# A change to a kernel

A Trainium2 kernel in raw Bass. Each change is traced through the code before it is run; then its result is given, and at the end why.

## The kernel

This version passes the check below. Parts that the changes do not touch are left out, as marked.

~~~python
import concourse.bass as bass
from concourse import mybir
from contextlib import ExitStack
def hyperbolic_gnn_layer(nc, x, src, dst, dist, att_w1, att_b1, att_w2, att_b2,
                         mlp_w1, mlp_b1, mlp_w2, mlp_b2, out):
    fp32 = mybir.dt.float32
    bf16 = mybir.dt.bfloat16
    i32 = mybir.dt.int32
    ALU = mybir.AluOpType
    ACT = mybir.ActivationFunctionType
    AX = mybir.AxisListType
    N, D = x.shape
    E = src.shape[0]
    P = 128
    NP = 125
    NB = N // NP
    EC = E // NP
    PAIR = 2 * P
    TG = 16
    PG = TG // 2
    LAG = 12
    NPAIR = (E + NB * (PAIR - 1)) // PAIR
    NG = -(-NPAIR // PG)
    assert NB * NP == N and EC * NP == E and NG % 2 == 1
    NPAIR = NG * PG
    J = 2 * NPAIR
    EPS = 1e-7
    SELF_MAX = -1.0000001
    MAGIC = 12582912.0
    NQ = -(-NB // 4)
    CHAIN = 11
    CHAIN_A = 6
    SC = 19
    MOVED = 140
    HOT = 4
    assert MOVED % HOT == 0 and (EC - MOVED) % SC == 0
    SCATTERS = (EC - MOVED) // SC
    LOW = 64
    WORD = 4096
    assert N < WORD
    ROOT50 = 50.0 ** 0.5
    sorted_dram = nc.dram_tensor("sorted_edges", (P * J, 2), fp32).ap()
    node_dram = nc.dram_tensor("node_rows", (N, 2 * D), fp32).ap()
    ctx = ExitStack()
    with ctx:
        def sb(name, shape, dt=fp32):
            return ctx.enter_context(nc.sbuf_tensor(name, shape, dt))
        def pb(name, shape, dt=fp32):
            return ctx.enter_context(nc.psum_tensor(name, shape, dt))
        def sem(name):
            return ctx.enter_context(nc.semaphore(name))
        parts = [sb(f"node_part{k}", [P, NB, 2 * D], bf16) for k in range(3)]
# ... lines 53 to 59 left out
        weighted = sb("weighted", [P, 2, 2, P])
# ... lines 61 to 63 left out
        square_out = sb("square_out", [P, 2, D], bf16)
# ... lines 65 to 69 left out
        before = sb("before", [P, P])
# ... lines 71 to 76 left out
        bucket_of = sb("bucket_of", [1, NPAIR + 1], i32)
# ... lines 78 to 84 left out
        small = sb("small", [P, 24, NB])
        counts = sb("counts", [P, NB])
        off = sb("off", [P, 5, NB])
        stats = sb("stats", [P, 2, 6])
        meanvar = sb("meanvar", [P, NB, 2])
        sort = sums[:, :, :].rearrange("p b d -> p (b d)")
        def col(k):
            return sort[0:NP, k * EC:(k + 1) * EC]
        src_i = col(0).bitcast(i32)
        dst_i = col(1).bitcast(i32)
        dist_in = col(2)
        src_f, buck, local, pos, ind, scan, tmp = (col(k) for k in range(3, 10))
        pos_i, lo_i, hi_i, row_i = (col(k).bitcast(i32) for k in (0, 7, 8, 0))
        ones_row = col(14)
        rec_src = sort[0:NP, 10 * EC:12 * EC].rearrange("p (t c) -> p t c", c=2)
        slot_f, tile_f = src_f, tmp
        word_parts = (col(12), col(14), col(13))
        dst_f = col(13)
        dist_terms = (col(4), col(5), col(6))
        rough = col(7).bitcast(bf16)[:, 0:EC]
        flat_recs = recs[:, :, :].rearrange("p j c -> p (j c)")
# ... lines 106 to 112 left out
        xin = tangents[0:NP, :, :, :].rearrange("p a t d -> p (a t) d")[:, 0:NB, :]
# ... lines 114 to 124 left out
        pair_iota = sb("pair_iota", [1, NPAIR])
        pair_acc = sb("pair_acc", [1, NPAIR])
        slot_idx = sb("slot_idx", [P, 2, SC], i32)
        slot_rec = sb("slot_rec", [P, 2, SC, 2])
        def quad_buffers(k):
            flat = parts[k][:, :, :].rearrange("p b d -> p (b d)").bitcast(fp32)
            return [flat[:, i * 1024:(i + 1) * 1024].rearrange("p (c n) -> p c n", c=2) for i in range(2)]
# ... lines 132 to 134 left out
        def quad(q):
            return range(4 * q, min(NB, 4 * q + 4))
        h_ps, z_ps, turn_ps, agg_ps = ([pb(f"{name}_ps{k}", [P, 2 * D]) for k in range(2)]
                                       for name in ("h", "z", "turn", "agg"))
        at_ps = [t[:, 0:P].bitcast(bf16) for t in turn_ps]
        def two(bank):
            return bank[:, :].rearrange("p (k d) -> p k d", k=2)
        s = {}
        for name in (
                "edges_in", "weights_in", "x_in", "mlp_in",
                "consts_ready", "pool_step", "pool_turn", "defaults", "w1_zeroed", "w1c_split", "tails_zero", "table_tails",
                "fill_out", "vec", "counted", "count_ps", "sort_done", "slot_filled",
                "scattered0", "scattered1", "recs_in", "tile_iota",
                "terms_ready", "hots_built", "hots_scaled", "hots_used", "recs_ready", "base_done",
                "var_ready", "std_ready", "h_ready", "sq_setup", "theta_ready", "root_ready",
                "log_arg", "log_ready", "coef_ready", "ht_ps", "ht_sb", "pq_ps", "pf_ready",
                "part0", "rest_ready", "part1", "part2", "q_ready", "h_out", "q_out",
                "buckets_ready", "idx_ready", *(f"gath{j}" for j in range(PG)), "onehots", "at_ready",
                "at_copied", "expanded", "silu_done", "neg_done", "mink_done", "xy_done",
                "u_ready", "sq_done", "dot_done", "w_vec", "w_act", "weighted_ready",
                "agg_summed", "agg_added", "h_back", "x_back", "tail_agg", "self_u", "self_sq",
# ... lines 156 to 158 left out
        def wait(eng, name, value):
            if not (isinstance(value, int) and value <= 0):
                eng.wait_ge(s[name], value)
        block = ctx.enter_context(nc.Block())
        def groups(eng, body):
            for g in range(3):
                body((0, g))
            with eng.Fori(1, (NG - 1) // 2) as i:
                body((i, 1))
                body((i, 2))
        def at(g, per, plus):
            i, o = g
            return per * o + plus if isinstance(i, int) else i * (2 * per) + (per * o + plus)
        def pair(g, j, n):
            return (g[0], g[1] + (j + n) // PG), (j + n) % PG
        def there(g):
            return not (isinstance(g[0], int) and g[1] < 0)
        def pairs_left(per_pair):
            for n in range(LAG):
                per_pair(*pair((0, NG - 1), PG - LAG, n))
        @block.sync
        def _(sp):
            for a, d in ((src, src_i), (dst, dst_i), (dist, dist_in)):
                sp.dma_start(d, a.rearrange("(p t) -> p t", p=NP)).then_inc(s["edges_in"], 16)
            sp.dma_start(xin, x.rearrange("(b l) d -> l b d", l=NP)).then_inc(s["x_in"], 16)
            for half in range(2):
                sp.dma_start(w1[:, :, half * D:(half + 1) * D],
                             att_w1[half * D:(half + 1) * D, :].rearrange("(c p) d -> p c d", p=P)) \
                    .then_inc(s["weights_in"], 16)
            for a, d in ((att_w1[2 * D:2 * D + 1, :], w1c), (att_b1[None, :], b1row),
                         (att_w2.rearrange("d o -> o d"), w2row), (mlp_b2[None, :], mb2row)):
                sp.dma_start(d[:, :], a.broadcast_to((P, D))).then_inc(s["weights_in"], 16)
            for c in range(2):
                sp.dma_start(mb1col[:, c:c + 1], mlp_b1[c * P:(c + 1) * P][:, None]).then_inc(s["weights_in"], 16)
            sp.dma_start(b2col[:, :], att_b2[None, :].broadcast_to((P, 1))).then_inc(s["weights_in"], 16)
            sp.wait_ge(s["defaults"], 1)
            sp.dma_start(sorted_dram.rearrange("(p j) c -> p (j c)", p=P),
                         flat_recs[:, 0:2 * J]).then_inc(s["fill_out"], 16)
            sp.wait_ge(s["tails_zero"], 1)
            sp.wait_ge(s["w1c_split"], 1)
            for k in range(3):
                sp.dma_start(parts[k][NP:P, :, D:2 * D],
                             w1c_parts[NP:P, k, None, :].broadcast_to((P - NP, NB, D))).then_inc(s["table_tails"], 16)
            rows = node_dram.rearrange("(b l) d -> l b d", l=NP)
            sp.wait_ge(s["h_ready"], 1)
            sp.dma_start(rows[:, :, 0:D], h).then_inc(s["h_out"], 16)
            sp.wait_ge(s["q_ready"], NB)
            sp.dma_start(rows[:, :, D:2 * D], xin).then_inc(s["q_out"], 16)
            sp.wait_ge(s["scattered0"], 16 * SC * ((SCATTERS + 1) // 2))
            sp.wait_ge(s["scattered1"], 16 * SC * (SCATTERS // 2))
            sp.wait_ge(s["hots_built"], 4 * MOVED)
            sp.wait_ge(s["hots_scaled"], 4 * MOVED)
            sp.dma_start(raw.rearrange("p j c -> p (j c)"),
                         sorted_dram.rearrange("(p j) c -> p (j c)", p=P)).then_inc(s["recs_in"], 16)
            sp.wait_ge(s["expanded"], NPAIR)
            sp.wait_ge(s["u_ready"], J)
            sp.dma_start(h, rows[:, :, 0:D]).then_inc(s["h_back"], 16)
            for a, d in ((mlp_w1, mw1), (mlp_w2, mw2)):
                sp.dma_start(d, a.rearrange("(c p) d -> p c d", p=P)).then_inc(s["mlp_in"], 16)
            sp.wait_ge(s["agg_summed"], NPAIR)
            sp.wait_ge(s["sq_done"], J)
            sp.dma_start(xin, x.rearrange("(b l) d -> l b d", l=NP)).then_inc(s["x_back"], 16)
            sp.wait_ge(s["out_ready"], 1)
            sp.dma_start(out.rearrange("(b l) d -> l b d", l=NP), xin).then_inc(s["out_done"], 16)
            sp.wait_ge(s["out_done"], 16)
        @block.gpsimd
        def _(pool):
            n = [0]
            def step(ins):
                n[0] += 1
                ins.then_inc(s["pool_step"], 1)
                pool.wait_ge(s["pool_step"], n[0])
            g = nc.gpsimd
            step(g.memset(recs[:, :, :], 0.0))
            pool.nop().then_inc(s["defaults"], 1)
            step(g.memset(ones[:, :], 1.0))
            step(g.affine_select(out=ident[:, :], in_=ones[:, :], compare_op=ALU.is_equal, fill=0.0, base=0,
# ... lines 236 to 241 left out
            step(g.iota(iota_f[:, :], pattern=[[1, P]], base=0, channel_multiplier=0,
                        allow_small_or_imprecise_dtypes=True))
            step(g.tensor_copy(iota_b[:, :], iota_f[:, :]))
            pool.nop().then_inc(s["consts_ready"], 1)
            pool.wait_ge(s["weights_in"], 16 * 9)
            g.memset(w1[0:1, 0, :], 0.0).then_inc(s["w1_zeroed"], 1)
            for k in range(3):
                step(g.memset(parts[k][96:P, :, :], 0.0))
            pool.nop().then_inc(s["tails_zero"], 1)
            pool.wait_ge(s["sort_done"], 1)
            pool.wait_ge(s["fill_out"], 16)
            g.iota(tile_iota, pattern=[[1, J]], base=0, channel_multiplier=0,
                   allow_small_or_imprecise_dtypes=True).then_inc(s["tile_iota"], 1)
            def scatter(i, slot, first_use, count):
                base = i * (2 * SC) + slot * SC
                if not first_use:
                    pool.wait_ge(s[f"scattered{slot}"], count * (16 * SC))
                g.tensor_copy(slot_idx[0:NP, slot, :], row_i[:, bass.ds(base, SC)]).then_inc(s["slot_filled"], 1)
                g.tensor_copy(slot_rec[0:NP, slot, :, :], rec_src[:, bass.ds(base, SC), :]).then_inc(s["slot_filled"], 1)
                pool.wait_ge(s["slot_filled"], i * 4 + 2 * slot + 2)
                pool.nop().then_inc(s["pool_turn"], 1)
                for c in range(SC):
                    g.indirect_dma_start(sorted_dram,
                                         bass.IndirectOffsetOnAxis(ap=slot_idx[0:NP, slot, c:c + 1], axis=0),
                                         slot_rec[0:NP, slot, c, :], None).then_inc(s[f"scattered{slot}"], 16)
# ... lines 267 to 280 left out
            def gather(gr):
                for j in range(PG):
                    wait(pool, "expanded", at(gr, PG, j + 1 - PG))
                    wait(pool, "u_ready", at(gr, TG, 2 * j + 2 - TG))
                    g.tensor_copy(idx_now[:, j, :], dst_of[:, bass.ds(at(gr, TG, 2 * j), 2)]) \
                        .then_inc(s["idx_ready"], 1)
                    pool.wait_ge(s["idx_ready"], at(gr, PG, j + 1))
                    pool.nop().then_inc(s["pool_turn"], 1)
                    for k in range(2):
                        g.indirect_dma_start(gathered[:, j, k, :], None, node_dram,
                                             bass.IndirectOffsetOnAxis(ap=idx_now[:, j, k:k + 1], axis=0)) \
                            .then_inc(s[f"gath{j}"], 16)
            groups(pool, gather)
        @block.tensor
        def _(pe):
            t = nc.tensor
            pe.wait_ge(s["consts_ready"], 1)
            pe.wait_ge(s["counted"], 1)
            t.matmul(agg_ps[0][0:NP, 0:NB], before[0:NP, 0:NP], counts[0:NP, :], start=True, stop=True)
            t.matmul(agg_ps[1][:, 0:NB], ones[0:NP, :], counts[0:NP, :], start=True, stop=True).then_inc(s["count_ps"], 1)
            pe.wait_ge(s["weights_in"], 16 * 9)
            pe.wait_ge(s["h_ready"], 1)
            pe.wait_ge(s["w1_zeroed"], 1)
            def turn(b):
                wait(pe, "ht_sb", b - 1)
                for c in range(2):
                    last = t.transpose(turn_ps[b % 2][:, c * NP:(c + 1) * NP], h[:, b, c * P:(c + 1) * P],
                                       ident[0:NP, 0:NP])
                last.then_inc(s["ht_ps"], 1)
            def move_column(c, slot, first=False, last=False):
                pe.wait_ge(s["hots_built"], c * 4 + 4)
                pe.wait_ge(s["hots_scaled"], c * 4 + 4)
                for k in range(6):
                    ins = t.matmul(agg_ps[k // 3][:, 0:J], slot_val[0:NP, slot, k, :], tile_hot[0:NP, slot, :],
                                   start=(first and k % 3 == 0), stop=(last and k % 3 == 2))
                ins.then_inc(s["hots_used"], 1)
            turn(0)
            for b in range(NB):
# ... lines 319 to 332 left out
                    move_column(i * HOT + slot, slot)
            for slot in range(HOT):
                move_column(MOVED - HOT + slot, slot, last=(slot == HOT - 1))
            bucket = [t.alloc_register(f"pe_bucket{j}") for j in range(2)]
            pe.wait_ge(s["buckets_ready"], 1)
            pe.wait_ge(s["part2"], NB)
            pe.wait_ge(s["table_tails"], 48)
            pe.wait_ge(s["sq_setup"], NB)
            def turn_onehots(gr, j):
                slot, ring = j % 2, (gr[1] % 2) * TG + 2 * j
                wait(pe, "onehots", at(gr, 3 * PG, 3 * j + 3))
                wait(pe, "at_copied", at(gr, PG, j - 1))
                for k in range(2):
                    last = t.transpose(at_ps[slot][:, k * P:(k + 1) * P], onehot[:, ring + k, :], ident_b[:, :])
                last.then_inc(s["at_ready"], 1)
            def load_bucket(gr, j):
                t.reg_load(bucket[j % 2], bucket_of[0:1, bass.ds(at(gr, PG, j), 1)])
# ... lines 350 to 365 left out
            def add_up(gr, j):
                if not there(gr):
                    return
                slot, par = j % 2, gr[1] % 2
                wait(pe, "weighted_ready", at(gr, TG, 2 * j + 2))
                wait(pe, "agg_added", at(gr, PG, j + 1))
                for k in range(2):
                    last = t.matmul(agg_ps[slot][0:NP, 0:D], weighted[:, slot, k, 0:NP],
                                    tangents[:, par, 2 * j + k, :], start=(k == 0), stop=(k == 1))
                last.then_inc(s["agg_summed"], 1)
            def pe_group(gr):
                for j in range(PG):
                    expand(gr, j)
                    turn_onehots(*pair(gr, j, 2))
                    load_bucket(*pair(gr, j, 1))
                    add_up(*pair(gr, j, -LAG))
# ... lines 382 to 388 left out
            def turn_sums(q):
                wait(pe, "t_sb", 2 * q)
                for c in range(2):
                    for n, b in enumerate(quad(q)):
                        last = t.transpose(turn_ps[c][:, n * NP:(n + 1) * NP], sums[0:NP, b, c * P:(c + 1) * P],
                                           ident[0:NP, 0:NP])
                last.then_inc(s["t_ps"], 1)
# ... lines 396 to 411 left out
                        last = t.matmul(agg_ps[b % 2][0:NP, 0:D], hidT[q % 2][:, f, n * NP:(n + 1) * NP],
                                        mw2[:, f, :], start=(f == 0), stop=(f == 1))
                    last.then_inc(s["m2_ps"], 1)
        @block.scalar
        def _(act):
            a = nc.scalar
            act.wait_ge(s["var_ready"], 1)
            a.activation(small[0:NP, 1, :], small[0:NP, 0, :], ACT.Sqrt).then_inc(s["std_ready"], 1)
            act.wait_ge(s["h_ready"], 1)
            act.wait_ge(s["base_done"], 1)
            for b in range(NB):
                wait(act, "sq_setup", b - 1)
                a.activation(square_out[0:NP, b % 2, 0:D - 1], h[:, b, 1:D], ACT.Square,
                             accum_out=small[0:NP, 2, b:b + 1]).then_inc(s["sq_setup"], 1)
            act.wait_ge(s["theta_ready"], 1)
            act.wait_ge(s["sq_setup"], NB)
            a.activation(small[0:NP, 6, :], small[0:NP, 5, :], ACT.Sqrt).then_inc(s["root_ready"], 1)
            a.activation(small[0:NP, 7, :], small[0:NP, 2, :], ACT.Sqrt).then_inc(s["root_ready"], 1)
            act.wait_ge(s["log_arg"], 1)
            a.activation(small[0:NP, 9, :], small[0:NP, 8, :], ACT.Ln).then_inc(s["log_ready"], 1)
            act.wait_ge(s["coef_ready"], 1)
            act.wait_ge(s["tails_zero"], 1)
            def scale_column(c, slot, first_use=False):
                if not first_use:
                    act.wait_ge(s["hots_used"], c + (1 - HOT))
                act.wait_ge(s["hots_built"], c * 4 + 1)
                for k in range(2, 6):
                    part = (*word_parts, *dist_terms)[k]
                    a.activation(slot_val[0:NP, slot, k, :], slot_hot[0:NP, slot, :], ACT.Copy,
                                 scale=part[:, bass.ds(c + (EC - MOVED), 1)]).then_inc(s["hots_scaled"], 1)
            def copy_turn(b):
                act.wait_ge(s["ht_ps"], b + 1)
                wait(act, "pq_ps", b - 1)
                a.activation(hT[:, b % 2, 0:2 * NP], turn_ps[b % 2][:, 0:2 * NP], ACT.Copy).then_inc(s["ht_sb"], 1)
            def second_part(b):
                act.wait_ge(s["rest_ready"], 2 * b + 2)
                a.activation(parts[1][0:NP, b, :].rearrange("p (a d) -> p a d", a=2), rest[0:NP, :, :], ACT.Copy) \
                    .then_inc(s["part1"], 1)
# ... lines 450 to 469 left out
            def copy_turned(gr, j):
                slot = j % 2
                wait(act, "at_ready", at(gr, PG, j + 1))
                wait(act, "expanded", at(gr, PG, j - 1))
                a.activation(onehot_t[:, slot, :, :].rearrange("p k e -> p (k e)"), at_ps[slot], ACT.Copy) \
                    .then_inc(s["at_copied"], 1)
            def hidden_layer(gr, j):
                slot = j % 2
                wait(act, "expanded", at(gr, PG, j + 1))
                wait(act, "dot_done", at(gr, TG, 2 * j - 2))
                a.activation(hidden[:, slot, :, :], two(z_ps[slot]), ACT.Silu) \
                    .then_inc(s["silu_done"], 1)
            def square_tangents(gr, j):
                if not there(gr):
                    return
                par = gr[1] % 2
                for k in range(2):
                    wait(act, "u_ready", at(gr, TG, 2 * j + k + 1))
                    wait(act, "sq_done", at(gr, TG, 2 * j + k - 1))
                    a.activation(square_out[:, k, 0:D - 1], tangents[:, par, 2 * j + k, 1:D], ACT.Square,
                                 accum_out=uu[:, par, 2 * j + k:2 * j + k + 1]).then_inc(s["sq_done"], 1)
# ... lines 491 to 507 left out
            def weigh_onehots(gr, j):
                if not there(gr):
                    return
                slot, par = j % 2, gr[1] % 2
                wait(act, "w_vec", at(gr, CHAIN, CHAIN))
                wait(act, "agg_summed", at(gr, PG, j - 1))
                for k in range(2):
                    a.activation(weighted[:, slot, k, 0:NP], onehot[:, par * TG + 2 * j + k, 0:NP], ACT.Copy,
                                 scale=weight[:, par, 2 * j + k:2 * j + k + 1]).then_inc(s["weighted_ready"], 1)
            def act_group(gr):
                for j in range(PG):
                    weigh_onehots(*pair(gr, j, -LAG))
                    hidden_layer(gr, j)
                    copy_turned(*pair(gr, j, 2))
                    square_tangents(*pair(gr, j, -1))
                    if j == 2:
                        roots((gr[0], gr[1] - 1))
# ... lines 525 to 536 left out
            def say(o, i, f, scale=1.0):
                n_said[0] += 1
                act.wait_ge(s["tail_ask"], n_said[0])
                a.activation(small[0:NP, o, :], small[0:NP, i, :], f, scale=scale).then_inc(s["tail_say"], 1)
# ... lines 541 to 563 left out
            for b in range(NB):
                act.wait_ge(s["y_ready"], b + 1)
                act.wait_ge(s["y_sq"], b) if b else None
                a.activation(square_out[0:NP, 1, 0:D - 1], sums[0:NP, b, 1:D], ACT.Square,
                             accum_out=small[0:NP, 13, b:b + 1]).then_inc(s["y_sq"], 1)
            say(15, 14, ACT.Sqrt)
        @block.vector
        def _(dve):
            v = nc.vector
            n = [0]
            def step(ins):
                n[0] += 1
                ins.then_inc(s["vec"], 1)
                dve.wait_ge(s["vec"], n[0])
            def sm(k, rows=NP):
                return small[0:rows, k, :]
            dve.wait_ge(s["edges_in"], 48)
            step(v.tensor_copy(src_f, src_i))
            step(v.tensor_scalar(buck, src_f, 1.0 / NP, 0.5 / NP - 0.5, ALU.mult, ALU.add))
            step(v.tensor_scalar(buck, buck, MAGIC, None, ALU.add))
            step(v.tensor_scalar(buck, buck, -MAGIC, None, ALU.add))
            step(v.scalar_tensor_tensor(local, buck, -float(NP), src_f, ALU.mult, ALU.add))
            for b in range(NB):
                step(v.tensor_scalar(ind, buck, float(b), None, ALU.is_equal, ALU.add,
                                     accum_out=counts[0:NP, b:b + 1]))
            dve.nop().then_inc(s["counted"], 1)
            step(v.memset(ones_row, 1.0))
            step(v.tensor_copy(dst_f, dst_i))
            step(v.tensor_scalar(word_parts[0], local, float(WORD), float(WORD), ALU.mult, ALU.add))
            step(v.tensor_tensor(rec_src[:, :, 0], word_parts[0], dst_f, ALU.add))
            step(v.tensor_copy(rec_src[:, :, 1], dist_in))
            dve.wait_ge(s["consts_ready"], 1)
            dve.wait_ge(s["count_ps"], 1)
            step(v.tensor_scalar(off[:, 0, :], agg_ps[1][:, 0:NB], 1.0 / PAIR, (PAIR - 1.0) / PAIR - 0.498,
# ... lines 598 to 600 left out
            step(v.tensor_tensor_scan(off[:, 1, :], ones[:, 0:NB], off[:, 0, :], 0.0, ALU.mult, ALU.add))
            step(v.tensor_tensor(off[:, 2, :], off[:, 1, :], off[:, 0, :], ALU.subtract))
            step(v.scalar_tensor_tensor(off[0:NP, 3, :], off[0:NP, 2, :], float(PAIR), agg_ps[0][0:NP, 0:NB],
                                        ALU.mult, ALU.add))
            step(v.tensor_scalar(off[0:NP, 4, :], off[0:NP, 3, :], -1.0, None, ALU.add))
            dve.nop().then_inc(s["base_done"], 1)
            for b in range(NB):
                step(v.tensor_scalar(ind, buck, float(b), None, ALU.is_equal))
                step(v.tensor_tensor_scan(scan, ones_row, ind, off[0:NP, 4, b:b + 1], ALU.mult, ALU.add))
                if b == 0:
                    step(v.tensor_tensor(pos, ind, scan, ALU.mult))
                else:
                    step(v.tensor_tensor(tmp, ind, scan, ALU.mult))
                    step(v.tensor_tensor(pos, pos, tmp, ALU.add))
            step(v.tensor_copy(pos_i, pos))
            step(v.tensor_scalar(lo_i, pos_i, P - 1, None, ALU.bitwise_and))
            step(v.tensor_scalar(hi_i, pos_i, P.bit_length() - 1, None, ALU.logical_shift_right))
            step(v.tensor_copy(src_f, lo_i))
            step(v.tensor_copy(tmp, hi_i))
            step(v.scalar_tensor_tensor(pos, src_f, float(J), tmp, ALU.mult, ALU.add))
            step(v.tensor_copy(row_i, pos))
            dve.nop().then_inc(s["sort_done"], 1)
            step(v.memset(pair_acc[:, :], 0.0))
            for b in range(NB - 1):
                step(v.scalar_tensor_tensor(pair_acc[:, :], pair_iota[:, :], off[0:1, 1, b:b + 1], pair_acc[:, :],
                                            ALU.is_ge, ALU.add))
            step(v.tensor_copy(bucket_of[:, 0:NPAIR], pair_acc[:, :]))
            step(v.memset(bucket_of[:, NPAIR:NPAIR + 1], 0))
            dve.nop().then_inc(s["buckets_ready"], 1)
            dve.wait_ge(s["weights_in"], 16 * 9)
            step(v.tensor_scalar(nb2col[:, :], b2col[:, :], -1.0, None, ALU.mult))
            step(v.tensor_copy(w1c_parts[:, 0, :], w1c[:, :]))
            step(v.tensor_tensor(w1c[:, :], w1c[:, :], w1c_parts[:, 0, :], ALU.subtract))
            step(v.tensor_copy(w1c_parts[:, 1, :], w1c[:, :]))
            step(v.tensor_tensor(w1c_parts[:, 2, :], w1c[:, :], w1c_parts[:, 1, :], ALU.subtract))
            dve.nop().then_inc(s["w1c_split"], 1)
            dve.wait_ge(s["x_in"], 16)
            for b in range(NB):
                step(v.bn_stats(stats[0:NP, b % 2, :], xin[:, b, :]))
                step(v.bn_aggr(meanvar[0:NP, b, :], stats[0:NP, b % 2, :]))
            step(v.tensor_scalar(sm(0), meanvar[0:NP, :, 1], 1e-5, None, ALU.add))
            dve.nop().then_inc(s["var_ready"], 1)
            dve.wait_ge(s["std_ready"], 1)
            step(v.reciprocal(sm(3), sm(1)))
            for b in range(NB):
                step(v.tensor_scalar(h[:, b, :], xin[:, b, :], meanvar[0:NP, b, 0:1], small[0:NP, 3, b:b + 1],
                                     ALU.subtract, ALU.mult))
            step(v.tensor_scalar(h, h, 0.0, None, ALU.max))
            dve.nop().then_inc(s["h_ready"], 1)
            step(v.tensor_scalar(sm(3), h[:, :, 0], 1.0 + EPS, None, ALU.max))
            step(v.tensor_scalar(sm(4), sm(3), -1.0, None, ALU.add))
            step(v.scalar_tensor_tensor(sm(5), sm(3), 1.0, sm(4), ALU.add, ALU.mult))
            dve.nop().then_inc(s["theta_ready"], 1)
            dve.wait_ge(s["root_ready"], 2)
            step(v.tensor_tensor(sm(8), sm(6), sm(3), ALU.add))
            dve.nop().then_inc(s["log_arg"], 1)
            step(v.tensor_scalar(sm(7), sm(7), 1e-15, None, ALU.max))
            step(v.reciprocal(sm(10), sm(7)))
            dve.wait_ge(s["log_ready"], 1)
            step(v.tensor_tensor(sm(11), sm(9), sm(10), ALU.mult))
            dve.nop().then_inc(s["coef_ready"], 1)
            step(v.tensor_tensor(sm(12), h[:, :, 0], h[:, :, 0], ALU.mult))
            step(v.tensor_tensor(sm(12), sm(2), sm(12), ALU.subtract))
# ... lines 664 to 676 left out
            def build_column(c, slot, first_use=False):
                here = bass.ds(c + (EC - MOVED), 1)
                if not first_use:
                    dve.wait_ge(s["hots_used"], c + (1 - HOT))
                v.tensor_scalar(slot_hot[0:NP, slot, :], iota_b[0:NP, :], slot_f[:, here], None,
                                ALU.is_equal).then_inc(s["hots_built"], 1)
                v.tensor_scalar(tile_hot[0:NP, slot, :], tile_iota[0:NP, :], tile_f[:, here], None,
                                ALU.is_equal).then_inc(s["hots_built"], 1)
                for k in range(2):
                    v.tensor_scalar(slot_val[0:NP, slot, k, :], iota_b[0:NP, :], slot_f[:, here],
                                    word_parts[k][:, here], ALU.is_equal, ALU.mult).then_inc(s["hots_built"], 1)
            dve.wait_ge(s["tails_zero"], 1)
            dve.wait_ge(s["table_tails"], 48)
            def third_part(b):
                dve.wait_ge(s["part1"], b + 1)
                v.tensor_tensor(parts[2][0:NP, b, :].rearrange("p (a d) -> p a d", a=2), rest[0:NP, :, :],
                                parts[1][0:NP, b, :].rearrange("p (a d) -> p a d", a=2),
                                ALU.subtract).then_inc(s["part2"], 1)
            for b in range(NB):
                if b:
# ... lines 697 to 703 left out
                    .then_inc(s["rest_ready"], 1)
                dve.wait_ge(s["part0"], 2 * b + 2)
                v.tensor_tensor(rest[0:NP, 1, :], pf[0:NP, b % 2, :], parts[0][0:NP, b, D:2 * D], ALU.subtract) \
                    .then_inc(s["rest_ready"], 1)
            third_part(NB - 1)
            dve.wait_ge(s["part2"], NB)
            for slot in range(HOT):
                build_column(slot, slot, first_use=True)
            with dve.Fori(1, MOVED // HOT) as i:
                for slot in range(HOT):
                    build_column(i * HOT + slot, slot)
            dve.wait_ge(s["recs_in"], 16)
            dve.wait_ge(s["hots_used"], MOVED)
            step(v.tensor_tensor(word, raw[:, :, 0], agg_ps[0][:, 0:J], ALU.add))
            step(v.tensor_copy(word_i, word))
            step(v.tensor_scalar(recs[:, 0:J, 1].bitcast(i32), word_i, WORD - 1, None, ALU.bitwise_and))
            step(v.tensor_scalar(high_i, word_i, WORD.bit_length() - 1, None, ALU.logical_shift_right))
            step(v.tensor_copy(recs[:, 0:J, 0], high_i))
            step(v.memset(recs[:, J:, :], 0.0))
            dve.nop().then_inc(s["recs_ready"], 1)
            step(v.tensor_scalar(recs[:, :, 0], recs[:, :, 0], -1.0, None, ALU.add))
            step(v.tensor_tensor(recs[:, 0:J, 2], raw[:, :, 1], agg_ps[1][:, 0:J], ALU.add))
# ... lines 726 to 729 left out
            step(v.tensor_tensor(dist_parts[:, :, 2], rest_d, dist_parts[:, :, 1], ALU.subtract))
            dve.nop().then_inc(s["agg_added"], 1)
            dve.nop().then_inc(s["agg_added"], 1)
            bucket = [v.alloc_register(f"dve_bucket{j}") for j in range(2)]
            def build_onehot(gr, j, k):
                ring = (gr[1] % 2) * TG + 2 * j
                wait(dve, "weighted_ready", at(gr, TG, 2 * j + 2 - 2 * TG))
                v.tensor_scalar(onehot[:, ring + k, 0:NP], iota_b[:, 0:NP],
                                recs[:, bass.ds(at(gr, TG, 2 * j + k), 1), 0], None,
                                ALU.is_equal).then_inc(s["onehots"], 1)
            def build_distance(gr, j):
                ring = (gr[1] % 2) * TG + 2 * j
                v.tensor_copy(onehot[:, ring:ring + 2, NP:P], dist_parts[:, bass.ds(at(gr, TG, 2 * j), 2), :]) \
                    .then_inc(s["onehots"], 1)
            def attention_dot(gr, j, k):
                if not there(gr):
                    return
                slot, par = j % 2, gr[1] % 2
                wait(dve, "silu_done", at(gr, PG, j + 1))
                wait(dve, "dot_done", at(gr, TG, 2 * j + k - 1))
                v.tensor_tensor_reduce(out=dot_out[:, k, :], in0=hidden[:, slot, k, :], in1=w2row[:, :],
                                       scale=1.0, scalar=0.0, op0=ALU.mult, op1=ALU.add,
                                       accum_out=logit[:, par, 2 * j + k:2 * j + k + 1]) \
                    .then_inc(s["dot_done"], 1)
            def load_bucket(gr, j):
                if there(gr):
                    v.reg_load(bucket[j % 2], bucket_of[0:1, bass.ds(at(gr, PG, j), 1)])
            def add_sums(gr, j):
                if not there(gr):
                    return
                b = v.snap(bucket[j % 2])
                wait(dve, "agg_summed", at(gr, PG, j + 1))
                wait(dve, "agg_added", at(gr, PG, j + 2))
                v.tensor_tensor(sums[0:NP, bass.ds(b, 1), :], agg_ps[j % 2][0:NP, None, 0:D],
                                sums[0:NP, bass.ds(b, 1), :], ALU.add).then_inc(s["agg_added"], 1)
# ... lines 765 to 790 left out
            def chain(gr, n, ins):
                ins.then_inc(s["w_vec"], 1)
                wait(dve, "w_vec", at(gr, CHAIN, n))
# ... lines 794 to 821 left out
            def vec_group(gr):
                for j in range(PG):
                    vec_pair(gr, j)
                    add_sums(*pair(gr, j, -LAG - 1))
                    load_bucket(*pair(gr, j, -LAG))
                    if j < 4:
                        to_weights((gr[0], gr[1] - 1), j)
# ... lines 829 to 838 left out
            def last_sums(gr, j):
                load_bucket(gr, j)
                add_sums(gr, j)
# ... lines 842 to 858 left out
            def ask():
                asked[0] += 1
                dve.nop().then_inc(s["tail_ask"], 1)
                dve.wait_ge(s["tail_say"], asked[0])
# ... lines 863 to 927 left out
_INS = ["x", "src", "dst", "edge_weight1", "L0_gnn_att_w1", "L0_gnn_att_b1", "L0_gnn_att_w2", "L0_gnn_att_b2",
        "L0_gnn_mlp_w1", "L0_gnn_mlp_b1", "L0_gnn_mlp_w2", "L0_gnn_mlp_b2"]
def kernel(**inputs):
# ... lines 931 to 936 left out
    for name in _INS:
# ... lines 938 to 941 left out
        args.append(nc.dram_tensor(f"in_{name}_dram", a.shape, _mybir.dt.from_np(a.dtype), kind="ExternalInput").ap())
    shape = inputs["x"].shape
    args.append(nc.dram_tensor("out_0_dram", shape, _mybir.dt.from_np(_np.dtype("float32")),
# ... lines 945 to 949 left out
~~~

## The check

Each version is built for the chip and then run in the instruction-level simulator with its race detector on. The run must end, and the outputs must be finite and agree with the reference within bounds. A version can fail by a data race, a semaphore race, a deadlock, NaN or inf, wrong values, a read of memory that it has not written, or a refusal by the build. The simulator fills memory that was never written with NaN and refuses most reads of bytes that still belong to an earlier tile.

## Change 1, to the kernel above

~~~diff
--- before.py
+++ after.py
@@ -93,7 +93,11 @@
         src_i = col(0).bitcast(i32)
         dst_i = col(1).bitcast(i32)
         dist_in = col(2)
-        src_f, buck, local, pos, ind, scan, tmp = (col(k) for k in range(3, 10))
+        src_f, buck, local, pos = (col(k) for k in range(3, 7))
+        tmp = col(9)
+        scans = (col(7), col(8), weighted[0:NP, :, :, :].rearrange("p a k m -> p (a k m)")[:, 0:EC])
+        picks = (col(9), col(0))
+        inds = [parts[0][0:NP, :, :].rearrange("p b d -> p (b d)")[:, b * EC:(b + 1) * EC] for b in range(NB)]
         pos_i, lo_i, hi_i, row_i = (col(k).bitcast(i32) for k in (0, 7, 8, 0))
         ones_row = col(14)
         rec_src = sort[0:NP, 10 * EC:12 * EC].rearrange("p (t c) -> p t c", c=2)
@@ -142,11 +146,11 @@
         s = {}
         for name in (
                 "edges_in", "weights_in", "x_in", "mlp_in",
-                "consts_ready", "pool_step", "pool_turn", "defaults", "w1_zeroed", "w1c_split", "tails_zero", "table_tails",
+                "consts_ready", "pool_step", "pool_turn", "defaults", "w1_zeroed", "w1c_split", "table_zeros", "table_tails",
                 "fill_out", "vec", "counted", "count_ps", "sort_done", "slot_filled",
                 "scattered0", "scattered1", "recs_in", "tile_iota",
                 "terms_ready", "hots_built", "hots_scaled", "hots_used", "recs_ready", "base_done",
-                "var_ready", "std_ready", "h_ready", "sq_setup", "theta_ready", "root_ready",
+                "x_summed", "x_squared", "x_centred", "var_ready", "std_ready", "rstd_ready", "h_ready", "sq_setup", "theta_ready", "root_ready",
                 "log_arg", "log_ready", "coef_ready", "ht_ps", "ht_sb", "pq_ps", "pf_ready",
                 "part0", "rest_ready", "part1", "part2", "q_ready", "h_out", "q_out",
                 "buckets_ready", "idx_ready", *(f"gath{j}" for j in range(PG)), "onehots", "at_ready",
@@ -194,13 +198,16 @@
             sp.wait_ge(s["defaults"], 1)
             sp.dma_start(sorted_dram.rearrange("(p j) c -> p (j c)", p=P),
                          flat_recs[:, 0:2 * J]).then_inc(s["fill_out"], 16)
-            sp.wait_ge(s["tails_zero"], 1)
+            for k in range(3):
+                sp.dma_start(parts[k][NP:P, :, 0:D],
+                             flat_recs[NP:P, None, J * 3:J * 3 + D // 2].bitcast(bf16).broadcast_to((P - NP, NB, D))) \
+                    .then_inc(s["table_zeros"], 16)
             sp.wait_ge(s["w1c_split"], 1)
             for k in range(3):
                 sp.dma_start(parts[k][NP:P, :, D:2 * D],
                              w1c_parts[NP:P, k, None, :].broadcast_to((P - NP, NB, D))).then_inc(s["table_tails"], 16)
             rows = node_dram.rearrange("(b l) d -> l b d", l=NP)
-            sp.wait_ge(s["h_ready"], 1)
+            sp.wait_ge(s["h_ready"], NB)
             sp.dma_start(rows[:, :, 0:D], h).then_inc(s["h_out"], 16)
             sp.wait_ge(s["q_ready"], NB)
             sp.dma_start(rows[:, :, D:2 * D], xin).then_inc(s["q_out"], 16)
@@ -245,11 +252,9 @@
             pool.nop().then_inc(s["consts_ready"], 1)
             pool.wait_ge(s["weights_in"], 16 * 9)
             g.memset(w1[0:1, 0, :], 0.0).then_inc(s["w1_zeroed"], 1)
-            for k in range(3):
-                step(g.memset(parts[k][96:P, :, :], 0.0))
-            pool.nop().then_inc(s["tails_zero"], 1)
             pool.wait_ge(s["sort_done"], 1)
             pool.wait_ge(s["fill_out"], 16)
+            pool.wait_ge(s["table_zeros"], 48)
             g.iota(tile_iota, pattern=[[1, J]], base=0, channel_multiplier=0,
                    allow_small_or_imprecise_dtypes=True).then_inc(s["tile_iota"], 1)
             def scatter(i, slot, first_use, count):
@@ -299,7 +304,7 @@
             t.matmul(agg_ps[0][0:NP, 0:NB], before[0:NP, 0:NP], counts[0:NP, :], start=True, stop=True)
             t.matmul(agg_ps[1][:, 0:NB], ones[0:NP, :], counts[0:NP, :], start=True, stop=True).then_inc(s["count_ps"], 1)
             pe.wait_ge(s["weights_in"], 16 * 9)
-            pe.wait_ge(s["h_ready"], 1)
+            pe.wait_ge(s["h_ready"], NB)
             pe.wait_ge(s["w1_zeroed"], 1)
             def turn(b):
                 wait(pe, "ht_sb", b - 1)
@@ -336,6 +341,7 @@
             bucket = [t.alloc_register(f"pe_bucket{j}") for j in range(2)]
             pe.wait_ge(s["buckets_ready"], 1)
             pe.wait_ge(s["part2"], NB)
+            pe.wait_ge(s["table_zeros"], 48)
             pe.wait_ge(s["table_tails"], 48)
             pe.wait_ge(s["sq_setup"], NB)
             def turn_onehots(gr, j):
@@ -415,11 +421,32 @@
         @block.scalar
         def _(act):
             a = nc.scalar
+            act.wait_ge(s["x_in"], 16)
+            for b in range(NB):
+                wait(act, "x_summed", b - 1)
+                a.activation(square_out[0:NP, b % 2, :], xin[:, b, :], ACT.Copy,
+                             accum_out=small[0:NP, 13, b:b + 1]).then_inc(s["x_summed"], 1)
+            act.wait_ge(s["x_summed"], NB)
+            a.activation(small[0:NP, 14, :], small[0:NP, 13, :], ACT.Copy, scale=-1.0 / D) \
+                .then_inc(s["x_summed"], 1)
+            act.wait_ge(s["x_summed"], NB + 1)
+            for b in range(NB):
+                wait(act, "x_squared", b - 1)
+                a.activation(square_out[0:NP, b % 2, :], xin[:, b, :], ACT.Square, bias=small[0:NP, 14, b:b + 1],
+                             accum_out=small[0:NP, 0, b:b + 1]).then_inc(s["x_squared"], 1)
             act.wait_ge(s["var_ready"], 1)
             a.activation(small[0:NP, 1, :], small[0:NP, 0, :], ACT.Sqrt).then_inc(s["std_ready"], 1)
-            act.wait_ge(s["h_ready"], 1)
-            act.wait_ge(s["base_done"], 1)
-            for b in range(NB):
+            for b in range(NB):
+                wait(act, "x_squared", NB if b == 0 else 0)
+                a.activation(xin[:, b, :], xin[:, b, :], ACT.Identity, bias=small[0:NP, 14, b:b + 1]) \
+                    .then_inc(s["x_centred"], 1)
+            act.wait_ge(s["rstd_ready"], 1)
+            for b in range(NB):
+                act.wait_ge(s["x_centred"], b + 1)
+                a.activation(h[:, b, :], xin[:, b, :], ACT.Relu, scale=small[0:NP, 3, b:b + 1]) \
+                    .then_inc(s["h_ready"], 1)
+            for b in range(NB):
+                act.wait_ge(s["h_ready"], b + 1)
                 wait(act, "sq_setup", b - 1)
                 a.activation(square_out[0:NP, b % 2, 0:D - 1], h[:, b, 1:D], ACT.Square,
                              accum_out=small[0:NP, 2, b:b + 1]).then_inc(s["sq_setup"], 1)
@@ -430,7 +457,7 @@
             act.wait_ge(s["log_arg"], 1)
             a.activation(small[0:NP, 9, :], small[0:NP, 8, :], ACT.Ln).then_inc(s["log_ready"], 1)
             act.wait_ge(s["coef_ready"], 1)
-            act.wait_ge(s["tails_zero"], 1)
+            act.wait_ge(s["sort_done"], 1)
             def scale_column(c, slot, first_use=False):
                 if not first_use:
                     act.wait_ge(s["hots_used"], c + (1 - HOT))
@@ -575,6 +602,10 @@
                 n[0] += 1
                 ins.then_inc(s["vec"], 1)
                 dve.wait_ge(s["vec"], n[0])
+            def mark(ins):
+                n[0] += 1
+                ins.then_inc(s["vec"], 1)
+                return n[0]
             def sm(k, rows=NP):
                 return small[0:rows, k, :]
             dve.wait_ge(s["edges_in"], 48)
@@ -584,8 +615,9 @@
             step(v.tensor_scalar(buck, buck, -MAGIC, None, ALU.add))
             step(v.scalar_tensor_tensor(local, buck, -float(NP), src_f, ALU.mult, ALU.add))
             for b in range(NB):
-                step(v.tensor_scalar(ind, buck, float(b), None, ALU.is_equal, ALU.add,
+                mark(v.tensor_scalar(inds[b], buck, float(b), None, ALU.is_equal, ALU.add,
                                      accum_out=counts[0:NP, b:b + 1]))
+            dve.wait_ge(s["vec"], n[0])
             dve.nop().then_inc(s["counted"], 1)
             step(v.memset(ones_row, 1.0))
             step(v.tensor_copy(dst_f, dst_i))
@@ -604,14 +636,26 @@
                                         ALU.mult, ALU.add))
             step(v.tensor_scalar(off[0:NP, 4, :], off[0:NP, 3, :], -1.0, None, ALU.add))
             dve.nop().then_inc(s["base_done"], 1)
-            for b in range(NB):
-                step(v.tensor_scalar(ind, buck, float(b), None, ALU.is_equal))
-                step(v.tensor_tensor_scan(scan, ones_row, ind, off[0:NP, 4, b:b + 1], ALU.mult, ALU.add))
-                if b == 0:
-                    step(v.tensor_tensor(pos, ind, scan, ALU.mult))
-                else:
-                    step(v.tensor_tensor(tmp, ind, scan, ALU.mult))
-                    step(v.tensor_tensor(pos, pos, tmp, ALU.add))
+            def rank(b):
+                return mark(v.tensor_tensor_scan(scans[b % 3], ones_row, inds[b], off[0:NP, 4, b:b + 1],
+                                                 ALU.mult, ALU.add))
+            ranked, picked = rank(0), 0
+            for b in range(NB + 1):
+                ranks, ranked = ranked, rank(b + 1) if b + 1 < NB else 0
+                if b:
+                    dve.wait_ge(s["vec"], picked)
+                if b > 1:
+                    mark(v.tensor_tensor(pos, pos, picks[(b - 1) % 2], ALU.add))
+                if b < NB:
+                    dve.wait_ge(s["vec"], ranks)
+                    picked = mark(v.tensor_tensor(pos if b == 0 else picks[b % 2], inds[b], scans[b % 3], ALU.mult))
+                if b == NB - 8:
+                    dve.wait_ge(s["x_squared"], NB)
+                    v.tensor_scalar(sm(0), sm(0), 1.0 / D, 1e-5, ALU.mult, ALU.add).then_inc(s["var_ready"], 1)
+                if b == NB - 4:
+                    dve.wait_ge(s["std_ready"], 1)
+                    v.reciprocal(sm(3), sm(1)).then_inc(s["rstd_ready"], 1)
+            dve.wait_ge(s["vec"], n[0])
             step(v.tensor_copy(pos_i, pos))
             step(v.tensor_scalar(lo_i, pos_i, P - 1, None, ALU.bitwise_and))
             step(v.tensor_scalar(hi_i, pos_i, P.bit_length() - 1, None, ALU.logical_shift_right))
@@ -620,13 +664,6 @@
             step(v.scalar_tensor_tensor(pos, src_f, float(J), tmp, ALU.mult, ALU.add))
             step(v.tensor_copy(row_i, pos))
             dve.nop().then_inc(s["sort_done"], 1)
-            step(v.memset(pair_acc[:, :], 0.0))
-            for b in range(NB - 1):
-                step(v.scalar_tensor_tensor(pair_acc[:, :], pair_iota[:, :], off[0:1, 1, b:b + 1], pair_acc[:, :],
-                                            ALU.is_ge, ALU.add))
-            step(v.tensor_copy(bucket_of[:, 0:NPAIR], pair_acc[:, :]))
-            step(v.memset(bucket_of[:, NPAIR:NPAIR + 1], 0))
-            dve.nop().then_inc(s["buckets_ready"], 1)
             dve.wait_ge(s["weights_in"], 16 * 9)
             step(v.tensor_scalar(nb2col[:, :], b2col[:, :], -1.0, None, ALU.mult))
             step(v.tensor_copy(w1c_parts[:, 0, :], w1c[:, :]))
@@ -634,19 +671,7 @@
             step(v.tensor_copy(w1c_parts[:, 1, :], w1c[:, :]))
             step(v.tensor_tensor(w1c_parts[:, 2, :], w1c[:, :], w1c_parts[:, 1, :], ALU.subtract))
             dve.nop().then_inc(s["w1c_split"], 1)
-            dve.wait_ge(s["x_in"], 16)
-            for b in range(NB):
-                step(v.bn_stats(stats[0:NP, b % 2, :], xin[:, b, :]))
-                step(v.bn_aggr(meanvar[0:NP, b, :], stats[0:NP, b % 2, :]))
-            step(v.tensor_scalar(sm(0), meanvar[0:NP, :, 1], 1e-5, None, ALU.add))
-            dve.nop().then_inc(s["var_ready"], 1)
-            dve.wait_ge(s["std_ready"], 1)
-            step(v.reciprocal(sm(3), sm(1)))
-            for b in range(NB):
-                step(v.tensor_scalar(h[:, b, :], xin[:, b, :], meanvar[0:NP, b, 0:1], small[0:NP, 3, b:b + 1],
-                                     ALU.subtract, ALU.mult))
-            step(v.tensor_scalar(h, h, 0.0, None, ALU.max))
-            dve.nop().then_inc(s["h_ready"], 1)
+            dve.wait_ge(s["h_ready"], NB)
             step(v.tensor_scalar(sm(3), h[:, :, 0], 1.0 + EPS, None, ALU.max))
             step(v.tensor_scalar(sm(4), sm(3), -1.0, None, ALU.add))
             step(v.scalar_tensor_tensor(sm(5), sm(3), 1.0, sm(4), ALU.add, ALU.mult))
@@ -685,8 +710,6 @@
                 for k in range(2):
                     v.tensor_scalar(slot_val[0:NP, slot, k, :], iota_b[0:NP, :], slot_f[:, here],
                                     word_parts[k][:, here], ALU.is_equal, ALU.mult).then_inc(s["hots_built"], 1)
-            dve.wait_ge(s["tails_zero"], 1)
-            dve.wait_ge(s["table_tails"], 48)
             def third_part(b):
                 dve.wait_ge(s["part1"], b + 1)
                 v.tensor_tensor(parts[2][0:NP, b, :].rearrange("p (a d) -> p a d", a=2), rest[0:NP, :, :],
@@ -707,11 +730,19 @@
                     .then_inc(s["rest_ready"], 1)
             third_part(NB - 1)
             dve.wait_ge(s["part2"], NB)
+            dve.wait_ge(s["table_tails"], 48)
             for slot in range(HOT):
                 build_column(slot, slot, first_use=True)
             with dve.Fori(1, MOVED // HOT) as i:
                 for slot in range(HOT):
                     build_column(i * HOT + slot, slot)
+            step(v.memset(pair_acc[:, :], 0.0))
+            for b in range(NB - 1):
+                step(v.scalar_tensor_tensor(pair_acc[:, :], pair_iota[:, :], off[0:1, 1, b:b + 1], pair_acc[:, :],
+                                            ALU.is_ge, ALU.add))
+            step(v.tensor_copy(bucket_of[:, 0:NPAIR], pair_acc[:, :]))
+            step(v.memset(bucket_of[:, NPAIR:NPAIR + 1], 0))
+            dve.nop().then_inc(s["buckets_ready"], 1)
             dve.wait_ge(s["recs_in"], 16)
             dve.wait_ge(s["hots_used"], MOVED)
             step(v.tensor_tensor(word, raw[:, :, 0], agg_ps[0][:, 0:J], ALU.add))
~~~

### Trace

1. The hunks in order.
 - Views: `scans` (columns 7, 8 and a view of `weighted`), `picks` (columns 9 and 0), `inds` (bf16 slices of `parts[0]`, rows 0:NP). `ind` and `scan` go.
 - Semaphores: `tails_zero` becomes `table_zeros`; `x_summed`, `x_squared`, `x_centred` and `rstd_ready` are new.
 - Sync: three DMAs put zeros into `parts[k][NP:P, :, 0:D]`, read from `flat_recs`; the `h_ready` wait becomes NB.
 - Pool: the memsets of `parts[k][96:P]` go; a wait for `table_zeros` 48 comes before the iota.
 - PE: `h_ready` NB, and `table_zeros` 48 before the pair work.
 - ScalarE: mean, variance, centring and Relu move here (`small` rows 13, 14, 0; `xin`, `h`, `square_out`); `base_done` goes, and `sort_done` replaces `tails_zero`.
 - VectorE: `mark`, a software-pipelined ranking, two statistics instructions inside that loop, no bn_stats; the `bucket_of` block and the `table_tails` wait move later.

2. Do `inds` get written before use, and do they meet another writer? `mark(v.tensor_scalar(inds[b], ...accum_out=counts[0:NP, b:b + 1]))` writes slice b for each b. The 0/1 values are exact in bf16. Each trip has its own slice and its own `counts` column, so missing waits between trips expose nothing; `dve.wait_ge(s["vec"], n[0])` precedes the `counted` nop. The zero and tail DMAs touch rows 125 to 127, the slices rows 0 to 124. The old memset began at row 96 and would have overlapped; it is removed. ScalarE's later table writes come after `coef_ready` and `sort_done`, both later in VectorE's waited chain than the last read of `inds`.

3. Ranking, first trips. Before the loop rank(0) writes `scans[0]`.
 - b=0: rank(1) writes `scans[1]`; VectorE waits rank(0), then `pos` = inds[0]*scans[0].
 - b=1: rank(2) writes `scans[2]`, then a wait for product 0, a wait for rank(1), and product 1 into `picks[1]`.
 - b=2: rank(3) rewrites `scans[0]`. Its reader was product 0, waited for at b=1. Then a wait for product 1, `pos += picks[1]`, a wait for rank(2), and product 2 into `picks[0]`.
 - b=3: rank(4) rewrites `scans[1]`, whose reader, product 1, was waited for at b=2. The wait for product 2 also covers the addition of b=2, which has a lower count.

4. Middle and last trips. At b, product b rewrites `picks[b % 2]`, last read by the addition issued at b-1 (it adds product b-2). That addition's count is below `picked` of b-1, for which trip b waits first. At b=NB-1 no rank is issued, and `ranks` holds rank(NB-1). At b=NB, `ranks` is 0 and unused; the wait for product NB-1 precedes its addition, and `dve.wait_ge(s["vec"], n[0])` precedes `pos_i`. All increments of `vec` come from one engine, whose queue the Trainium skill (PSUM page) calls strict FIFO.

5. Are the scratch columns free? Column 0 was `src_i`, consumed by the first copy into `src_f`. Column 9 is `tmp`, rewritten only after the ranking by `tensor_copy(tmp, hi_i)`. Columns 7 and 8 become `lo_i` and `hi_i` afterwards. `weighted` holds 2*2*128 = 512 fp32 per partition; its printed ScalarE writes come in the pair loop, after `recs_ready`-era work. EC must not exceed 512; its value is not printed. `sort` holds 15 columns of EC within NB*D.

6. ScalarE statistics. `x_in` 16 guards the first read of `xin`. Trip b reuses slot b%2 of `square_out` after `x_summed` reaches b-1, which covers trip b-2. `x_summed` NB guards row 13; NB+1 guards row 14 = -sum/D. Square with that bias accumulates the squared deviations in row 0. The Trainium skill (activation tables page) has the accumulator add the fp32 results, so bf16 scratch output loses no precision in the sums.

7. Can the exchange deadlock? VectorE at b=NB-8 waits `x_squared` NB, which needs only `x_in`. It then signals `var_ready`; ScalarE takes Sqrt and signals `std_ready`; at b=NB-4 VectorE waits that and signals `rstd_ready`. ScalarE's centring, behind that Sqrt, waits further only for its own `x_squared`, and Relu needs `rstd_ready` and its own `x_centred`. No edge runs back. Neither plain statistics instruction disturbs `vec`.

8. Are the values and lifetimes right? Identity adds -mean in place, and Relu with a positive per-row scale equals max(0, (x-mean)*rstd). `sm(3)` is overwritten by VectorE only after `h_ready` NB, after every Relu read it. `xin` is refilled later only behind results that depend on `h_ready`. Could `h` overlay a live sort column now that it is written earlier? Column 3 and columns 12 to 14 are read long after `h` in both versions, so `h` is not in `sums`. Its definition is left out.

9. Does dropping `base_done` open PSUM or `off`? `h_ready` now comes from ScalarE, but Relu waits `rstd_ready`, which VectorE issues after its waited reads of `agg_ps`. PE's next work therefore remains behind those reads.

10. Zero DMAs. The source is `flat_recs[NP:P, None, J * 3:J * 3 + D // 2]`, zero since the recs memset that `defaults` follows. D//2 fp32 become D bf16, which matches the destination. Columns from J*3 lie beyond the `2 * J` fill. Whether `recs` reaches J*3 + D//2 is not shown; `recs[:, J:, :]` shows only that a tail exists. Overwriting is guarded: the pool's iota waits 48, and VectorE's writes of `recs[:, 0:J, 1]`, `recs[:, 0:J, 0]` and `recs[:, 0:J, 2]` come after `recs_in`, which follows the scatters, which follow that wait. The count is the full total of three DMAs.

11. Tables read by PE: rows 0:NP behind `part2`, rows NP:P halves behind `table_zeros` 48 and `table_tails` 48. Every byte is written. The moved `table_tails` wait still precedes `build_column`; ScalarE's `scale_column` follows through `hots_built`. The part writes are in 0:NP, disjoint from the DMA rows.

12. Bucket block. It now follows the Fori; `step` waits on `vec`, which the loop body never touches, so the static counts hold. PE waits `buckets_ready` after its column moves, while VectorE needs nothing from beyond those moves before signalling. `off` and `pair_iota` are their own tensors. No cycle.

13. expand, kernel, roots, to_weights, vec_pair and several overlay definitions are left out. No printed line gives a fault. The riskiest new access is the reuse of `scans` and `picks` without a wait per instruction, closed by `dve.wait_ge(s["vec"], picked)`; the extent of `flat_recs` stays a residual doubt that would be a build refusal or bounds fault. The forecast is a pass.

Verdict before the run: it passes the check (chance of passing: 76 in 100).

### Result

The version passed the check.

## Why change 1 passed

A near version failed with a semaphore race:

~~~text
SemaphoreRace: SP (I-71) increments semaphore 110:table_tails from 48 to 64 and is not ordered after Pool (I-119)'s wait for it >= 48, which can be met by SP (I-67) (incremented it to 16), SP (I-68) (incremented it to 32), SP (I-69) (incremented it to 48) and also by SP (I-68) (incremented it to 32), SP (I-69) (incremented it to 48) and this update: on hardware the wait may pass after either.
~~~

From that version to this one:

~~~diff
--- before.py
+++ after.py
@@ -147,5 +147,5 @@
         for name in (
                 "edges_in", "weights_in", "x_in", "mlp_in",
-                "consts_ready", "pool_step", "pool_turn", "defaults", "w1_zeroed", "w1c_split", "table_tails",
+                "consts_ready", "pool_step", "pool_turn", "defaults", "w1_zeroed", "w1c_split", "table_zeros", "table_tails",
                 "fill_out", "vec", "counted", "count_ps", "sort_done", "slot_filled",
                 "scattered0", "scattered1", "recs_in", "tile_iota",
@@ -202,5 +202,5 @@
                 sp.dma_start(parts[k][NP:P, :, 0:D],
                              flat_recs[NP:P, None, J * 3:J * 3 + D // 2].bitcast(bf16).broadcast_to((P - NP, NB, D))) \
-                    .then_inc(s["table_tails"], 16)
+                    .then_inc(s["table_zeros"], 16)
             sp.wait_ge(s["w1c_split"], 1)
             for k in range(3):
@@ -255,5 +255,5 @@
             pool.wait_ge(s["sort_done"], 1)
             pool.wait_ge(s["fill_out"], 16)
-            pool.wait_ge(s["table_tails"], 48)
+            pool.wait_ge(s["table_zeros"], 48)
             g.iota(tile_iota, pattern=[[1, J]], base=0, channel_multiplier=0,
                    allow_small_or_imprecise_dtypes=True).then_inc(s["tile_iota"], 1)
@@ -342,5 +342,6 @@
             pe.wait_ge(s["buckets_ready"], 1)
             pe.wait_ge(s["part2"], NB)
-            pe.wait_ge(s["table_tails"], 96)
+            pe.wait_ge(s["table_zeros"], 48)
+            pe.wait_ge(s["table_tails"], 48)
             pe.wait_ge(s["sq_setup"], NB)
             def turn_onehots(gr, j):
@@ -730,5 +731,5 @@
             third_part(NB - 1)
             dve.wait_ge(s["part2"], NB)
-            dve.wait_ge(s["table_tails"], 96)
+            dve.wait_ge(s["table_tails"], 48)
             for slot in range(HOT):
                 build_column(slot, slot, first_use=True)
~~~

The easiest place to break is the Pool wait for the zero DMAs. `pool.wait_ge(s["table_zeros"], 48)` must mean that all three have landed. Only those DMAs increment `table_zeros`, 3 × 16 = 48, so 48 has a single meaning. It is the semaphore's full total.

In the near version the zero DMAs and the three tail DMAs all incremented `table_tails`, to 96 in total, while Pool waited for 48. The message names SP (I-67), (I-68) and (I-69) as one set that meets the wait, and I-68, I-69 with I-71 as another. I-67 to I-69 are the zero DMAs. I-71 is the first tail DMA, behind the wait for `w1c_split`.

That wait orders I-71 after VectorE's split, neither after the zero DMAs' completion nor after Pool's wait, so I-71's 16 could replace I-67's. The DMA skill page agrees: completion is not FIFO per issuing engine, and two DMAs in flight that share a semaphore can satisfy an intermediate count early. The rule therefore comes from the message and that page.

The waits for 96 on PE and VectorE asked for the total and are not named. In the original kernel `table_tails` had only the tail DMAs, and Pool memsets with `tails_zero` did the zeros.

The trace in hindsight. The forecast was right. Step 10 decided it: "the pool's iota waits 48" and "The count is the full total of three DMAs". It did not spell out that the tail DMAs increment a different semaphore, though step 11 names the two waits separately. Step 13 ranked the pipelined `scans` and `picks` as the riskiest access instead.



The pass settles, for the simulator, the doubt of step 10 about the extent of `flat_recs` and that of step 5 about EC against 512. Steps 5, 8 and 10 rested on shapes or definitions that are left out, as each of them says. No chip was run.

To carry over. When a change adds DMAs beside others that already signal a semaphore, check that each increment which a wait does not count is ordered after that wait or after the increments it counts, or that the new DMAs have a semaphore of their own.
